# A change to a kernel

A Trainium2 kernel in raw Bass. Each change is traced through the code before it is run; then its result is given, and at the end why.

## The inputs

The reference program's inputs, by name, type and shape:

~~~text
x: float32 [64, 32, 256]
cond_2048: float32 [64, 256]
L0_cond_W_ih: float32 [256, 768]
L0_cond_W_hh: float32 [256, 768]
L0_cond_b_ih: float32 [768]
L0_cond_b_hh: float32 [768]
L0_attn_Wq: float32 [2048, 256]
L0_attn_Wk: float32 [2048, 256]
L0_attn_Wv: float32 [2048, 256]
L0_attn_Wo: float32 [256, 2048]
L0_attn_gq: float32 [128]
L0_attn_gk: float32 [128]
L0_cond2_b: float32 [256]
L0_ffn_w_gate: float32 [1024, 256]
L0_ffn_w_up: float32 [1024, 256]
L0_ffn_w_down: float32 [256, 1024]
L0_ffn_ln_weight: float32 [1024]
L1_cond_W_emb: float32 [256, 512]
L1_cond_b_emb: float32 [512]
L1_cond_g_norm: float32 [256]
L1_cond_W_qkv: float32 [256, 768]
L1_cond_g_q: float32 [16]
L1_cond_g_k: float32 [16]
L1_cond_W_out: float32 [256, 256]
L1_attn_gamma: float32 [256]
L1_attn_Wq: float32 [256, 2048]
L1_attn_Wkv: float32 [256, 256]
L1_attn_Wo: float32 [2048, 256]
L1_ffn_w_fc: float32 [1024, 256]
L1_ffn_w_proj: float32 [256, 1024]
~~~

## The kernel

This version passes the check below. Parts that the changes do not touch are left out, as marked.

~~~python
from contextlib import ExitStack
import numpy as np
import concourse.bass as bass
from concourse import mybir
F32 = mybir.dt.float32
BF16 = mybir.dt.bfloat16
I32 = mybir.dt.int32
ALU = mybir.AluOpType
ACT = mybir.ActivationFunctionType
AX = mybir.AxisListType
P = 128
B, T, D = 64, 32, 256
KD = D // P
H, HD = 16, 128
CD = 16
F = 1024
# ... lines 17 to 22 left out
NA = 8
BA = B // NA
TA = BA * T
GA = TA // P
HU = H // 2
UNITS = 2 * NA
HT = 4
QK_TILES = GA * 2 * HU // HT
V_TILES = GA * HU // HT
TILES = QK_TILES + V_TILES
PAIRS = GA * HU // HT
BLK = 64
NBLK = 2 * F * D // BLK // P
QMAX = 15
SHRINKS = np.linspace(0.4, 1.0, 16)
NS = len(SHRINKS)
PIECES = 8
# ... lines 40 to 47 stand in the diff
W5_PARTS = (0, 4), (4, 7), (7, 8)
class Tally:
    def __init__(self, sem, per_trip):
        self.sem, self.per_trip, self.n = sem, per_trip, 0
    def raised_by(self, ins):
        self.n += 1
        ins.then_inc(self.sem, 1)
        return ins
    def at(self, trip, n):
        return trip * self.per_trip + n
    def end_trip(self):
        assert self.n == self.per_trip, (self.sem, self.n, self.per_trip)
        self.n = 0
def layers(nc, io, out):
    with ExitStack() as ctx:
        def sb(name, shape, dt=F32):
            return ctx.enter_context(nc.sbuf_tensor(name, shape, dt))
# ... lines 65 to 75 left out
        shrink_tab = sb("shrink_tab", [P, 2, NS])
# ... lines 77 to 85 left out
        ffn_mem = sb("ffn_mem", [P, 4 * F])
        gate_q = ffn_mem[:, 0:F].bitcast(BF16).rearrange("p (k n) -> p k n", k=KD)
        up_q = ffn_mem[:, F:2 * F].bitcast(BF16).rearrange("p (k n) -> p k n", k=KD)
        down_q = ffn_mem[:, 2 * F:3 * F].bitcast(BF16).rearrange("p (k n) -> p k n", k=KF)
        ln_row = ffn_mem[:, 3 * F:4 * F]
        fc_t = ffn_mem[:, 0:2 * F].rearrange("p (k n) -> p k n", k=KD)
        proj_t = ffn_mem[:, 2 * F:4 * F].rearrange("p (k n) -> p k n", k=KF)
# ... lines 93 to 113 left out
        gates = carve(gru_mem, 4 * B).rearrange("p (m b) -> p m b", m=4)
        keep = carve(gru_mem, 2 * B).rearrange("p (m b) -> p m b", m=2)
        fresh = carve(gru_mem, 2 * B).rearrange("p (m b) -> p m b", m=2)
        h_pad = carve(gru_mem, 2 * KD * 2 * B).rearrange("p (u k n) -> p u k n", u=2, k=KD)
        carve_at[0] = 0
        bias_rows = x_res[0:2].rearrange("p g d -> p (g d)")[:, 0:3 * D]
        bias_pick = stats[0:2, 0:3 * P].rearrange("p (j n) -> p j n", j=3)
        cand = probs_t[:, 0, :].rearrange("p (m b) -> p m b", m=2)
        w_emb = sb("w_emb", [P, KD * 2 * D])
        raw = gru_mem[:, 4096:6144], gru_mem[:, 6144:8192], work[:, 10752:12800]
        abs_sums = stats[:, 440:443]
        w5 = work[:, 0:NBLK * BLK]
        w5_tmp = work[:, 4096:4096 + 3 * 6 * PC].rearrange("p (u j n) -> p u j n", u=3, j=6)
        w5_scaled = [[ffn_mem[:, j * PC:(j + 1) * PC] for j in range(4)],
                     [probs_t[:, 1 + 4 * j:5 + 4 * j, :].rearrange("p e n -> p (e n)") for j in range(3)] + [w5_tmp[:, 1, 5, :]],
                     [ffn_mem[:, j * PC:(j + 1) * PC] for j in range(4)]]
        w5_abs = ffn_mem[:, 2048:2048 + PC]
# ... lines 131 to 138 stand in the diff
            return ap.unsqueeze(2).broadcast_to([P, PB, BLK])
        hc = work[:, 0:512].rearrange("p (k n) -> p k n", k=KD)
        qk_raw = work[:, 512:4608].rearrange("p (g s n) -> p g s n", g=GA, s=2)
        v_tok = work[:, 4608:6656].rearrange("p (g n) -> p g n", g=GA)
        qk_t = work[:, 6656:8704].rearrange("p (u s h n) -> p u s h n", u=2, s=2, h=HT)
        sq = work[:, 8704:9728].rearrange("p (u n) -> p u n", u=2)
        att = work[:, 10240:10752].rearrange("p (e j) -> p e j", j=T)
        att_t = work[:, 9728:10240].rearrange("p (e j) -> p e j", j=T)
        o_t = gru_mem[:, 0:H * TA].rearrange("p (h n) -> p h n", h=H)
        qk_ms = stats[:, 0:32]
        qk_r = stats[:, 32:64]
        qk_tmp = stats[:, 128:160]
        row_max = stats[:, 64:80]
        row_sum = stats[:, 80:96]
        x_t = work[:, 10752:11264].rearrange("p (k n) -> p k n", k=KD)
        y_t = work[:, 11264:11776].rearrange("p (k n) -> p k n", k=KD)
        y_tok = work[:, 11776:12288].rearrange("p (g n) -> p g n", g=GA)
# ... lines 156 to 193 left out
        k_rot = work[:, 9728:10240].rearrange("p (s n) -> p s n", s=2)
        v1 = sb("v1", [P, GA, GB, HD])
        p1_t = work[:, 10496:11520].rearrange("p (g n) -> p g n", g=GA)
        r_att = work[:, 11520:12544].rearrange("p (g e j) -> p g e j", g=GA, j=T)
        q_cos = gru_mem[:, 0:4096].rearrange("p (h n) -> p h n", h=H)
        q_sin = gru_mem[:, 4096:8192].rearrange("p (h n) -> p h n", h=H)
        w5_back = gru_mem[:, 0:NBLK * BLK]
        x3_buf = work[:, 12544:13056].rearrange("p (g n) -> p g n", g=GA)
        h2_t = h_all[:, 0, 1:T + 1, :].rearrange("p t b -> p (t b)").rearrange("p (f n) -> p f n", f=KF)
        states = h_all[:, 1, 1:T + 1, :].rearrange("p t b -> p (t b)")
        x3_t = states[:, 0:512].rearrange("p (k n) -> p k n", k=KD)
        y3_t = states[:, 512:1024].rearrange("p (k n) -> p k n", k=KD)
        relu = states[:, 1024:1536].rearrange("p (u n) -> p u n", u=2)
        k_tmp = states[:, 1536:2048].rearrange("p (s n) -> p s n", s=2)
        const_in, gru_in, steps_in, emb_in, raw_in, w5_in, wqk_in, wvo_in, x_in, x2_out = \
            (sem(n) for n in ("const_in", "gru_in", "steps_in", "emb_in", "raw_in", "w5_in", "wqk_in", "wvo_in", "x_in",
                                      "x2_out"))
# ... lines 211 to 220 stand in the diff
        h_on, h_kept, rz_sum, cand_sum, rz_on, cand_on, cand_in, carry_on = \
            (tally(n, k) for n, k in (("h_on", 1), ("h_kept", 1), ("rz_sum", 1), ("cand_sum", 1), ("rz_on", 1),
                                      ("cand_on", 1), ("cand_in", 2), ("carry_on", 3)))
        hc_on = tally("hc_on", KD)
        proj_sum, proj_kept, sq_on, ss_on, kn_on, turned, t_on, s_sum, s_on, z_on, e_on, p_on, pt_on, \
            pv_sum, ot_on = \
            (tally(n, k) for n, k in (
                ("proj_sum", TILES), ("proj_kept", TILES), ("sq_on", QK_TILES), ("ss_on", QK_TILES), ("kn_on", GA), ("turned", PAIRS), ("t_on", PAIRS), ("s_sum", PAIRS), ("s_on", PAIRS),
                ("z_on", 1), ("e_on", 1), ("p_on", 1), ("pt_on", 1), ("pv_sum", PAIRS), ("ot_on", PAIRS)))
        soft_step, norm_step = tally("soft_step", 6), tally("norm_step", 12)
        wo_sum, x1_on, x1_turned, xt_on, conv_on, y_turned, ytok_on, yq_on, yq_turned, yqt_on, gu_sum, sil_on, hid_on, \
            hss_on, hidw_on, hms_on, hr_on, hq_on, hq_turned, hqt_on, down_sum, x2_on, ffn_step = \
            (tally(n, k) for n, k in (
                ("wo_sum", GA), ("x1_on", GA), ("x1_turned", 1), ("xt_on", 1), ("conv_on", 2 * T), ("y_turned", 1),
                ("ytok_on", 1), ("yq_on", 1), ("yq_turned", 1), ("yqt_on", 1), ("gu_sum", 4 * GA), ("sil_on", 2 * GA),
                ("hid_on", 2 * GA), ("hss_on", GA), ("hidw_on", GA), ("hms_on", GA), ("hr_on", GA), ("hq_on", GA),
                ("hq_turned", GA), ("hqt_on", GA), ("down_sum", GA), ("x2_on", GA), ("ffn_step", 5 + 5 * GA)))
# ... lines 238 to 264 left out
        @block.sync
        def _(sp):
            for dst, src in ((bias_rows, io["gru_bias"]), (bias_pick, io["bias_pick"]), (w_ih, io["W_ih"]),
                             (x_steps[:, :, 0:4 * B], io["x_steps"][:, :, 0:4 * B])):
                sp.dma_start(dst, src).then_inc(gru_in, 16)
            sp.dma_start(w5, io["w5"]).then_inc(w5_in, 16)
            sp.dma_start(x_steps[:, :, 4 * B:], io["x_steps"][:, :, 4 * B:])\
                .then_inc(steps_in, 16)
            for dst, src in ((ident[:], "ident"), (trig[:], "trig"), (cols[:, 0:12], "cols"), (ln_row, "ln_row"),
                             (gqk_row[:], "gqk_row"), (shrink_tab[:], "shrinks")):
                sp.dma_start(dst, io[src]).then_inc(const_in, 16)
            sp.dma_start(w_emb[:], io["W_emb"]).then_inc(emb_in, 16)
            for j, src in enumerate(("Wq", "Wk")):
                sp.dma_start(w_big[:, j, :], io[src]).then_inc(wqk_in, 16)
            for j, src in ((2, "Wv"), (3, "Wo")):
                sp.dma_start(w_big[:, j, :], io[src]).then_inc(wvo_in, 16)
# ... lines 281 to 287 stand in the diff
            for dst, src in zip(raw, ("w_gate", "w_up", "w_down")):
                sp.dma_start(dst, io[src]).then_inc(raw_in, 16)
            sp.dma_start(x_in_buf, io["x_tok"][:, 0:GA, :]).then_inc(x_in, 16)
            with sp.Fori(0, NA - 1) as c:
                sp.wait_ge(x1_on.sem, GA * c + GA)
                sp.dma_start(x_in_buf, io["x_tok"][:, bass.ds(GA * c + GA, GA), :]).then_inc(x_in, 16)
                sp.wait_ge(x2_on.sem, GA * c + GA)
                sp.dma_start(out[:, bass.ds(GA * c, GA), :], x1).then_inc(x2_out, 16)
            sp.wait_ge(proj_sum.sem, UNITS * TILES)
            for dst, src in ((wq1, "Wq1"), (wo1, "Wo1"), (w_qkv, "W_qkv"), (w_out, "W_out"), (w_kv, "W_kv")):
                sp.dma_start(dst, io[src]).then_inc(wb_in, 16)
            sp.wait_ge(x1_on.sem, NA * GA)
            sp.wait_ge(x2_out, (NA - 1) * 16)
            sp.dma_start(x_c, out[:, 0:GA, :]).then_inc(xc_in, 16)
            sp.dma_start(eye_pad, io["eye_pad"]).then_inc(eye_in, 16)
            sp.wait_ge(w5_out, 16 * len(W5_PARTS))
            sp.dma_start(w5_back, w5_dram).then_inc(w5_again, 16)
            sp.wait_ge(x2_on.sem, GA * NA)
            sp.dma_start(out[:, GA * (NA - 1):GA * NA, :], x1).then_inc(y_out, 16)
            sp.wait_ge(y_out, 16)
            sp.dma_start(x_r, out[:, 0:GA, :]).then_inc(xr_in, 16)
            def load_c(c):
                sp.wait_ge(xn_on.sem, c)
                sp.dma_start(x_c, out[:, bass.ds(c * GA, GA), :]).then_inc(xc_in, 16)
            def load_r(c):
                sp.wait_ge(x3_on.sem, c * GA)
                sp.dma_start(x_r, out[:, bass.ds(c * GA, GA), :]).then_inc(xr_in, 16)
            def store(c):
                sp.wait_ge(y_on.sem, c + 1)
                sp.dma_start(out[:, bass.ds(c * GA, GA), :], y_buf).then_inc(y_out, 16)
# ... lines 318 to 320 left out
            with sp.Fori(0, NA - 4) as c:
# ... lines 322 to 328 left out
            sp.wait_ge(y_out, (NA + 1) * 16)
        @block.tensor
        def _(pe):
            def input_part(pair, u, rows):
# ... lines 333 to 339 left out
                for m in rows:
                    dst = rz(u)[:, m] if m < 4 else nin(u)[:, m - 4]
                    for k in range(KD):
                        pe.matmul(dst, w_ih[:, k, m * P:(m + 1) * P], x_steps[:, k, bass.ds(pair * 2 * B, 2 * B)],
# ... lines 344 to 356 left out
            with pe.Fori(0, T // 4 - 1) as two_pairs:
# ... lines 358 to 380 left out
            def tile(j, index, parity, g, h0):
                if not (isinstance(index, int) and index < 2):
                    pe.wait_ge(proj_kept.sem, index - 1)
                for k in range(KD):
                    at = k * H * HD + h0 * HD
                    mm = pe.matmul(bank(parity), hc[:, k, g * P:(g + 1) * P], w_big[:, j, at:at + HT * HD],
# ... lines 387 to 395 left out
            def turn(unit, n, first):
                g, half = n // 2, n % 2
                pe.wait_ge(kn_on.sem, unit * GA + g + 1)
                if not (first and n == 0):
                    pe.wait_ge(t_on.sem, unit * PAIRS + n)
                for s in range(2):
                    for h in range(HT):
                        at = (half * HT + h) * HD
                        mm = pe.transpose(bank(2 + s)[:, h * P:(h + 1) * P], qk_raw[:, g, s, at:at + HD], ident[:])
                mm.then_inc(turned.sem, 1)
            def scores(unit, n, first):
# ... lines 407 to 409 left out
                elif not first:
# ... lines 411 to 456 left out
            def chunk(i, attend, ffn, more):
                c = i - 1
                first = isinstance(i, int) and i == 0
                if attend:
                    for n in range(PAIRS):
                        turn(2 * i, n, first)
                        qk_tiles(2 * i + 1, 1, (2 * n,))
                        scores(2 * i, n, first)
                        qk_tiles(2 * i + 1, 1, (2 * n + 1,))
                if ffn:
                    pe.wait_ge(ot_on.sem, PAIRS * 2 * i)
                    if not (isinstance(c, int) and c == 0):
# ... lines 469 to 472 left out
                if first:
# ... lines 474 to 540 left out
            with pe.Fori(0, NA - 2) as last:
                chunk(last + 1, True, True, True)
# ... lines 543 to 585 left out
            def q_heads(c, heads):
                for h in heads:
                    if h == 2:
                        pe.wait_ge(v1_on.sem, c + 1)
                    elif h == 3:
                        pe.wait_ge(kr_on.sem, c + 1)
                    elif h >= 4:
# ... lines 593 to 633 left out
            def turn_rows(c):
                pe.wait_ge(xn_on.sem, c + 1)
                if not (isinstance(c, int) and c == 0):
# ... lines 637 to 721 left out
                                           start=(f == 0), stop=(f == KF - 1))
                    mm.then_inc(pj_sum.sem, 1)
            pe.wait_ge(w_out_on.sem, 1)
            pe.wait_ge(wb_in, 16 * 5)
            pe.wait_ge(pads_on.sem, 3)
            turn_rows(0)
            chunk1(-1, True, False, False, True)
            turn_w5()
            chunk1(0, True, True, False, True)
            with pe.Fori(0, NA - 3) as last:
                chunk1(last + 1, True, True, True, True)
            chunk1(NA - 2, True, True, True, False)
            chunk1(NA - 1, False, True, True, False)
            chunk1(NA, False, False, True, False)
        @block.scalar
        def _(act):
# ... lines 738 to 744 stand in the diff
                    act.wait_ge(rz_sum.sem, t + 1)
                    act.activation(gates, rz(u)[:, :, s, :], ACT.Tanh, scale=0.5).then_inc(rz_on.sem, 1)
                    if step:
                        scaled(quad, step - 1, 0, 2)
                    elif not first:
# ... lines 750 to 765 stand in the diff
                        act.wait_ge(shr_pre.sem, quad + 1)
                    if not (isinstance(quad, int) and quad == 0):
                        act.wait_ge(shr_err.sem, 3 * quad + g - 2)
                for j, n in list(enumerate(GROUPS[g]))[begin:end]:
                    act.activation(w5_tmp[:, g, j, :], w5_abs, ACT.Identity, bias=magic_col[:],
# ... lines 771 to 788 stand in the diff
            def keep_tile(dst, index, parity):
                act.wait_ge(proj_sum.sem, index + 1)
                act.activation(dst, bank(parity), ACT.Copy).then_inc(proj_kept.sem, 1)
            def keep_qk(unit, first, tiles):
                for n in tiles:
                    g, j, half = n // 4, n // 2 % 2, n % 2
                    if not first:
                        act.wait_ge(turned.sem, unit * PAIRS - PAIRS + 2 * g + half + 1)
                    if first and n < len(W5_PARTS) * 3 and n % 3 == 0:
                        act.wait_ge(w5_out, 16 * (n // 3 + 1))
                    keep_tile(qk_raw[:, g, j, half * 512:(half + 1) * 512], unit * TILES + n, n % 2)
            def keep_v(unit, first, tiles):
                for n in tiles:
                    if not first and n == 0:
                        act.wait_ge(pv_sum.sem, unit * PAIRS)
                    keep_tile(v_tok[:, n // 2, n % 2 * 512:(n % 2 + 1) * 512], unit * TILES + QK_TILES + n, n % 2)
            def take_scores(unit, n):
                act.wait_ge(s_sum.sem, unit * PAIRS + n + 1)
                if not (isinstance(unit, int) and unit == 0) and n == 0:
# ... lines 808 to 845 left out
            def chunk(i, attend, ffn, more):
                c = i - 1
                first = isinstance(i, int) and i == 0
                if attend:
# ... lines 850 to 855 left out
                    if first:
                        act.wait_ge(raw_in, 16 * 3)
                        for j, dst in enumerate((gate_q, up_q, down_q)):
                            raw_sum_on.raised_by(act.activation(dst.rearrange("p a b -> p (a b)"), raw[j], ACT.Abs,
                                                                accum_out=abs_sums[:, j:j + 1]))
                    if not first:
# ... lines 862 to 914 left out
            with act.Fori(0, NA - 2) as last:
                chunk(last + 1, True, True, True)
# ... lines 917 to 930 left out
            def row_squares(c):
                act.wait_ge(xc_in, 16 * c + 16)
                for g in range(GA):
                    if not (isinstance(c, int) and c == 0 and g == 0):
# ... lines 935 to 943 left out
            def take_cond_scores(c, g, half):
                act.wait_ge(cs_sum.sem, 2 * GA * c + 2 * g + half + 1)
                if half == 0 and not (isinstance(c, int) and c == 0):
# ... lines 947 to 955 left out
            def keep_cond_outputs(c, g):
                act.wait_ge(cpv_sum.sem, GA * c + g + 1)
                if not (isinstance(c, int) and c == 0 and g == 0):
# ... lines 959 to 963 left out
            def keep_rot_outputs(c, g):
                if g == 0 and not (isinstance(c, int) and c == 0):
# ... lines 966 to 1023 left out
                if prep:
                    row_squares(i + 2)
                if ffn:
                    relus(ni)
            act.wait_ge(pads_on.sem, 3)
            row_squares(0)
            chunk1(-1, True, False, False, True)
            keep_w5()
            chunk1(0, True, True, False, True)
            with act.Fori(0, NA - 3) as last:
                chunk1(last + 1, True, True, True, True)
            chunk1(NA - 2, True, True, True, False)
            chunk1(NA - 1, False, True, True, False)
            chunk1(NA, False, False, True, False)
        @block.gpsimd
        def _(pool):
            const_on.raised_by(pool.memset(ones[:], 1.0))
# ... lines 1041 to 1047 stand in the diff
                    pool.wait_ge(h_on.sem, t + 2)
                    pool.tensor_tensor(h_all[:, :, bass.ds(t + 1, 1), :],
                                       h_pad[:, 1 - s, :, (1 - s) * B:(2 - s) * B].unsqueeze(2),
                                       ones[:, 0:KD * B].rearrange("p (k o b) -> p k o b", k=KD, o=1), ALU.mult)\
# ... lines 1052 to 1073 stand in the diff
                    pool.tensor_copy(hc[:, k, :].rearrange("p (b t) -> p b t", t=T),
                                     h_all[:, k, 1:T + 1, bass.ds(i * BA, BA)].rearrange("p t b -> p b t"))\
                        .then_inc(hc_on.sem, 1)
            def squares(unit, tiles):
                for n in tiles:
                    g, j, half = n // 4, n // 2 % 2, n % 2
                    pool.wait_ge(proj_kept.sem, unit * TILES + n + 1)
                    if not (isinstance(unit, int) and unit == 0 and n < 2):
                        pool.wait_ge(ss_on.sem, unit * QK_TILES + n - 1)
                    part = qk_raw[:, g, j, half * 512:(half + 1) * 512]
                    pool.tensor_tensor(sq[:, n % 2, :], part, part, ALU.mult).then_inc(sq_on.sem, 1)
            def spread(unit, first, squared):
                pool.wait_ge(p_on.sem, unit + 1)
                pool.wait_ge(sq_on.sem, squared)
                if first:
                    pool.wait_ge(pads_on.sem, 1)
                else:
                    pool.wait_ge(pv_sum.sem, unit * PAIRS)
# ... lines 1092 to 1105 left out
            def chunk(i, attend, ffn, more):
                first = isinstance(i, int) and i == 0
                if attend:
                    squares(2 * i + 1, range(QK_TILES))
                    spread(2 * i, first, (2 * i + 2) * QK_TILES)
                if more:
                    pool.wait_ge(proj_sum.sem, (2 * i + 2) * TILES)
                    chunk_in(i + 1)
                    squares(2 * i + 2, range(0, 6))
                if attend:
                    spread(2 * i + 1, False, (2 * i + 2) * QK_TILES + (6 if more else 0))
                if ffn:
                    weigh(i - 1, 0)
                if more:
                    squares(2 * i + 2, range(6, QK_TILES))
                if ffn:
                    hidden_rms(i - 1, 0)
                    weigh(i - 1, 1)
                    hidden_rms(i - 1, 1)
# ... lines 1125 to 1130 stand in the diff
            chunk(0, True, False, True)
            with pool.Fori(0, NA - 2) as last:
                chunk(last + 1, True, True, True)
            chunk(NA - 1, True, True, False)
            chunk(NA, False, True, False)
            pool.wait_ge(x2_on.sem, NA * GA)
            pads_on.raised_by(pool.memset(c_pad, 0.0))
            pads_on.raised_by(pool.memset(c_v, 0.0))
            pads_on.raised_by(pool.memset(v1[:], 0.0))
            def row_rms(c):
                pool.wait_ge(xms_on.sem, c + 1)
                pool.tensor_tensor(x_rms, x_ms, minus_half[:, 0:GA], ALU.pow).then_inc(xr_on.sem, 1)
            def cond_squares(c):
                for g in range(GA):
                    pool.wait_ge(cqkv_kept.sem, 3 * c + 2 * g + 1)
                    pool.tensor_tensor(c_sq[:, g, :], c_qk[:, g, :], c_qk[:, g, :], ALU.mult).then_inc(csq_on.sem, 1)
            def relu_squares(c):
# ... lines 1148 to 1163 left out
            with pool.Fori(0, NA - 3) as last:
                chunk1(last + 1, True, True, True, True)
# ... lines 1166 to 1169 left out
        def _(dve):
            def link(ins, step=prep_step, trip=0, fill=None):
                step.raised_by(ins)
                if fill is not None:
                    next(fill, None)
                dve.wait_ge(step.sem, step.at(trip, step.n))
# ... lines 1176 to 1187 left out
                            dve.wait_ge(conv_on.sem, 2 * T * c + KD * lag + k - 1)
                            ins = dve.scalar_tensor_tensor(dst[:, :, lag:], src[:, :, :T - lag], tap,
                                                           dst[:, :, lag:], ALU.mult, ALU.add)
                        ins.then_inc(conv_on.sem, 1)
            def rsqrt(link_up, y, x, tmp):
                link_up(dve.tensor_scalar(tmp.bitcast(I32), x.bitcast(I32), 1, None, ALU.logical_shift_right))
                link_up(dve.tensor_scalar(y.bitcast(I32), tmp.bitcast(I32), -1.0, float(0x5f3759df), ALU.mult, ALU.add))
                for _ in range(3):
                    link_up(dve.tensor_tensor(tmp, y, y, ALU.mult))
                    link_up(dve.scalar_tensor_tensor(tmp, tmp, -0.5, x, ALU.mult, ALU.mult))
                    link_up(dve.scalar_tensor_tensor(y, tmp, 1.5, y, ALU.add, ALU.mult))
            def per_row(ap, n):
                return ap.unsqueeze(2).broadcast_to([ap.shape[0], ap.shape[1], n])
            dve.wait_ge(gru_in, 16 * 6)
            dve.wait_ge(h_kept.sem, 1)
            dve.tensor_copy(h_pad[:, 0, :, 0:B], taps).then_inc(h_on.sem, 1)
            def piece_in(quad):
# ... lines 1205 to 1222 stand in the diff
                piece, base = w5[:, bass.ds(quad * PC, PC)], bases[:, bass.ds(quad * PB, PB)]
                dve.wait_ge(shr_err.sem, 3 * quad + 3)
                slink(dve.tensor_tensor(err, err, shrinks_sq.unsqueeze(2).broadcast_to([P, NS, PB]), ALU.mult))
                slink(dve.tensor_reduce(best_err, err.rearrange("p s b -> p b s"), AX.X, ALU.min))
                slink(dve.tensor_tensor(pick, err, best_err.unsqueeze(1).broadcast_to([P, NS, PB]), ALU.is_gt))
# ... lines 1228 to 1239 stand in the diff
                dve.wait_ge(sq_act.sem, 3 * quad + g + 1)
                dve.tensor_reduce(err[:, GROUPS[g][0]:GROUPS[g][-1] + 1, :].rearrange("p s b -> p (s b)"),
                                  blocks(w5_tmp[:, g, 0:len(GROUPS[g]), :].rearrange("p j n -> p (j n)")),
                                  AX.X, ALU.add).then_inc(shr_err.sem, 1)
            def round_off(quad, g):
                tmp = w5_tmp[:, g, 0:len(GROUPS[g]), :]
# ... lines 1246 to 1252 stand in the diff
            def recurrence(quad, first, last):
                for step in range(4):
                    u, s = step // 2, step % 2
                    t = 4 * quad + step
                    h_old = h_pad[:, s, :, s * B:(s + 1) * B]
                    h_new = h_pad[:, 1 - s, :, (1 - s) * B:(2 - s) * B]
                    dve.wait_ge(cand_sum.sem, t + 1)
                    dve.wait_ge(rz_on.sem, t + 1)
                    dve.scalar_tensor_tensor(cand, gates[:, 0:2], 1.0, nhid(u)[:, :, s, :], ALU.add, ALU.mult)\
                        .then_inc(cand_in.sem, 1)
                    dve.wait_ge(cand_in.sem, 2 * t + 1)
                    dve.scalar_tensor_tensor(cand, cand, 0.5, nin(u)[:, :, s, :], ALU.mult, ALU.add)\
                        .then_inc(cand_in.sem, 1)
                    dve.scalar_tensor_tensor(keep, gates[:, 2:4], 1.0, h_old, ALU.add, ALU.mult).then_inc(carry_on.sem, 1)
                    dve.tensor_scalar(fresh, gates[:, 2:4], -0.5, 0.5, ALU.mult, ALU.add).then_inc(carry_on.sem, 1)
                    dve.wait_ge(cand_on.sem, t + 1)
                    dve.wait_ge(carry_on.sem, 3 * t + 2)
                    dve.tensor_tensor(fresh, fresh, cand, ALU.mult).then_inc(carry_on.sem, 1)
                    dve.wait_ge(carry_on.sem, 3 * t + 3)
                    if not (first and step == 0):
                        dve.wait_ge(h_kept.sem, t)
                    dve.scalar_tensor_tensor(h_new, keep, 0.5, fresh, ALU.mult, ALU.add).then_inc(h_on.sem, 1)
                    if step == 0:
# ... lines 1276 to 1282 stand in the diff
                            piece_in(quad + 1)
                    else:
                        if step == 1 and not first:
                            errors(quad - 1, 2)
                        round_off(quad, step - 1)
# ... lines 1288 to 1295 stand in the diff
            with dve.Fori(0, T // 4 - 2) as before:
                recurrence(before + 1, False, False)
            recurrence(T // 4 - 1, False, True)
            errors(T // 4 - 1, 1)
            errors(T // 4 - 1, 2)
            piece_out(T // 4 - 1)
            dve.wait_ge(h_kept.sem, T + 1)
            dve.wait_ge(h_on.sem, T + 1)
            dve.wait_ge(film_sum.sem, 1)
            for m in range(4):
                src = bank(5)[:, m * B:(m + 1) * B]
                if m < KD:
                    link(dve.tensor_scalar(film[:, 0, m, :], src, cols[:, BE0 + m:BE0 + m + 1], 1.0, ALU.add, ALU.add))
                    film_on.raised_by(dve.tensor_scalar(film[:, 0, m, :], film[:, 0, m, :],
                                                        cols[:, GN0 + m:GN0 + m + 1], None, ALU.mult))
                else:
# ... lines 1312 to 1317 left out
            def ternary():
                dve.wait_ge(raw_sum_all.sem, 1)
                link(dve.tensor_scalar(cols[:, WM0:WM0 + 3], bank(7)[:, 0:3], 1.0 / (F * D), 1e-5, ALU.mult, ALU.max))
                link(dve.reciprocal(cols[:, WM0 + 3:WM0 + 6], cols[:, WM0:WM0 + 3]))
                for j, dst in enumerate((gate_q, up_q, down_q)):
# ... lines 1323 to 1325 left out
            def sums(unit, tiles):
                for n in tiles:
                    g, j, half = n // 4, n // 2 % 2, n % 2
                    dve.wait_ge(sq_on.sem, unit * QK_TILES + n + 1)
                    at = (2 * g + j) * HU + half * HT
                    dve.tensor_reduce(qk_ms[:, at:at + HT], sq[:, n % 2, :].rearrange("p (h d) -> p h d", d=HD),
# ... lines 1332 to 1339 left out
            def normalise_k(unit):
                for g in range(GA):
                    part = qk_raw[:, g, 1, :].rearrange("p (h d) -> p h d", d=HD)
                    at = (2 * g + 1) * HU
                    dve.tensor_tensor(part, part, per_row(qk_r[:, at:at + HU], HD), ALU.mult).then_inc(kn_on.sem, 1)
# ... lines 1345 to 1354 left out
            def soft_out(unit, first):
# ... lines 1356 to 1359 left out
                ulink(dve.reciprocal(row_sum, row_sum))
                ulink(dve.tensor_tensor(att, att, per_row(row_sum, T), ALU.mult))
                soft_step.end_trip()
                if not first:
                    dve.wait_ge(pt_on.sem, unit)
                dve.transpose(att_t.rearrange("p e j -> p (e j)"), att.rearrange("p e j -> p (e j)")).then_inc(p_on.sem, 1)
            def quantise_y(c, flink):
# ... lines 1367 to 1369 left out
                flink(dve.reciprocal(y_scale, y_max))
# ... lines 1371 to 1388 left out
            def quantise_hidden(c, g, flink):
# ... lines 1390 to 1395 left out
                flink(dve.reciprocal(h_rc, h_max))
# ... lines 1397 to 1402 left out
            def chunk(i, attend, ffn, more):
                c = i - 1
                first = isinstance(i, int) and i == 0
                def flink(ins):
                    link(ins, ffn_step, c)
                if attend:
# ... lines 1409 to 1411 left out
                    soft_out(2 * i, first)
                    normalise_k(2 * i + 1)
                if first:
                    ternary()
                if ffn:
                    dve.wait_ge(x_in, 16 * c + 16)
                    if not (isinstance(c, int) and c == 0):
# ... lines 1419 to 1452 left out
            with dve.Fori(0, NA - 2) as last:
                chunk(last + 1, True, True, True)
# ... lines 1455 to 1471 left out
            def film_rows(c, clink):
                def of_sequence(j, k):
                    return film[:, j, k, bass.ds(c * BA, BA)].unsqueeze(2).broadcast_to([P, BA, T])
# ... lines 1475 to 1490 left out
            def cond_norm(c, g, clink):
                part = c_qk[:, g, :].rearrange("p (e d) -> p e d", d=CD)
                clink(dve.tensor_tensor(c_pad[:, g, :, 0:CD], part, per_row(c_r[:, 32 * g:32 * g + 32], CD), ALU.mult))
# ... lines 1494 to 1499 left out
            def cond_soft_out(c, g, clink):
                dve.wait_ge(ce_on.sem, GA * c + g + 1)
                clink(dve.tensor_reduce(c_sum, c_att[:, g], AX.X, ALU.add))
                clink(dve.reciprocal(c_sum, c_sum))
                clink(dve.tensor_tensor(c_att[:, g], c_att[:, g], per_row(c_sum, T), ALU.mult))
                if not (isinstance(c, int) and c == 0 and g == 0):
# ... lines 1506 to 1527 left out
            def turn_k(c, rlink):
                dve.wait_ge(kv_sum.sem, 2 * c + 1)
                for j, tabs in enumerate(((cos_k, sin_k2), (sin_k, cos_k2))):
# ... lines 1531 to 1545 left out
            def rot_soft_in(c, g, rlink):
                att1 = r_att[:, g]
                dve.wait_ge(sc_sum.sem, GA * c + g + 1)
                if not (isinstance(c, int) and c == 0):
# ... lines 1550 to 1555 left out
            def rot_soft_out(c, g, rlink):
# ... lines 1557 to 1559 left out
                rlink(dve.reciprocal(r_sum, r_sum))
# ... lines 1561 to 1627 left out
            with dve.Fori(0, NA - 3) as last:
                chunk1(last + 1, True, True, True, True)
# ... lines 1630 to 1641 left out
def host_layouts(inp):
# ... lines 1643 to 1657 left out
    step = np.zeros((2, 3, 2 * B), np.float32)
    step[0, 0], step[1, 0], step[0, 1], step[1, 2] = 1, 1, 1, 1
    return {
# ... lines 1661 to 1666 left out
        "bias_pick": step,
# ... lines 1668 to 1682 left out
        "w5": np.concatenate([flat(rows(a["L1_ffn_w_fc"])), flat(rows(a["L1_ffn_w_proj"]))], 1),
# ... lines 1684 to 1701 left out
~~~

## The check

Each version is built for the chip and then run in the instruction-level simulator with its race detector on. The run must end, and the outputs must be finite and agree with the reference within bounds. A version can fail by a data race, a semaphore race, a deadlock, NaN or inf, wrong values, a read of memory that it has not written, or a refusal by the build. The simulator fills memory that was never written with NaN and refuses most reads of bytes that still belong to an earlier tile.

## Change 1, to the kernel above

~~~diff
--- before.py
+++ after.py
@@ -40,8 +40,9 @@
 PC = NBLK * BLK // PIECES
 PB = NBLK // PIECES
 GROUPS = (range(0, 6), range(6, 11), range(11, 16))
-BY_DVE = 2
-REST = NS - len(GROUPS) * BY_DVE
+BY_DVE = (2, 1, 1)
+REST_END = [sum(len(GROUPS[i]) - BY_DVE[i] for i in range(g + 1)) for g in range(len(GROUPS))]
+REST = REST_END[-1]
 MAGIC = 12582912.0
 NEG = -1e30
 INT8 = 127.0
@@ -131,8 +132,8 @@
         err = ffn_mem[:, 2560:2560 + NS * PB].rearrange("p (s b) -> p s b", s=NS)
         pick = ffn_mem[:, 2688:2688 + NS * PB].rearrange("p (s b) -> p s b", s=NS)
         bases = ffn_mem[:, 2816:2816 + NBLK * BLK // PC * PB]
-        amax, base, inv_base, best_err, best_shr, scale5 = \
-            (ffn_mem[:, 2880 + PB * j:2880 + PB * (j + 1)] for j in range(6))
+        amax, base, inv_base, best_err, best_shr, inv_shr, scale5 = \
+            (ffn_mem[:, 2880 + PB * j:2880 + PB * (j + 1)] for j in range(7))
         def blocks(ap):
             return ap.rearrange("p (b e) -> p b e", e=BLK)
         def per_block(ap):
@@ -211,10 +212,11 @@
         const_on = tally("const_on", 0)
         raw_sum_on, raw_sum_all, prep_step = tally("raw_sum_on", 0), tally("raw_sum_all", 0), tally("prep_step", 0)
         ternary_on = tally("ternary_on", 0)
-        shr_pre, shr_raised, shr_cut, shr_scaled, rest_dve, rest_pool, sq_pool, sq_act, shr_err, in_step, out_step = \
+        shr_pre, shr_raised, shr_cut, shr_scaled, rest_dve, rest_pool, sq_pool, sq_act, w5_based, w5_on, shr_err, \
+            in_step, out_step = \
             (tally(n, k) for n, k in (("shr_pre", 1), ("shr_raised", NS), ("shr_cut", 3), ("shr_scaled", REST),
-                                      ("rest_dve", 3), ("rest_pool", REST), ("sq_pool", 3), ("sq_act", 3),
-                                      ("shr_err", 3), ("in_step", 5), ("out_step", 11)))
+                                      ("rest_dve", 3), ("rest_pool", REST), ("sq_pool", 3), ("sq_act", 3), ("w5_based", 1), ("w5_on", 1),
+                                      ("shr_err", 3), ("in_step", 4), ("out_step", 10)))
         w5_turned, w5_kept = tally("w5_turned", 0), tally("w5_kept", 0)
         w5_out, w5_again = sem("w5_out"), sem("w5_again")
         film_sum, film_on = tally("film_sum", 0), tally("film_on", 0)
@@ -281,7 +283,7 @@
             for n, (begin, end) in enumerate(W5_PARTS):
                 if n:
                     sp.wait_ge(w5_out, 16 * n)
-                sp.wait_ge(out_step.sem, out_step.at(end, 0))
+                sp.wait_ge(w5_on.sem, end)
                 sp.dma_start(w5_dram[:, begin * PC:end * PC], w5[:, begin * PC:end * PC]).then_inc(w5_out, 16)
             sp.wait_ge(h_on.sem, T + 1)
             sp.wait_ge(h_kept.sem, T + 1)
@@ -738,7 +740,7 @@
             for dst, src in ((w_hh, "W_hh"), (taps, "condT")):
                 act.dma_start(dst, io[src]).then_inc(gru_in, 16)
             act.wait_ge(const_on.sem, 3)
-            def recurrence(quad, first):
+            def recurrence(quad, first, last):
                 for step in range(4):
                     u, s = step // 2, step % 2
                     t = 4 * quad + step
@@ -750,16 +752,26 @@
                         raised(quad, 0, 0, 2)
                     act.wait_ge(cand_in.sem, 2 * t + 2)
                     act.activation(cand, cand, ACT.Tanh).then_inc(cand_on.sem, 1)
+                    if step == 0 and first:
+                        absolute(0)
                     if step:
                         scaled(quad, step - 1, 2, NS)
                     else:
                         raised(quad, 0, 0 if first else 2, NS)
+                    if step in (1, 2):
+                        raised(quad, step, 0, NS)
                     if step >= 2:
                         squares(quad, step - 2)
                     elif step == 0 and not first:
                         squares(quad - 1, 2)
-                    if step in (1, 2):
-                        raised(quad, step, 0, NS)
+                    if step == 3 and not last:
+                        absolute(quad + 1)
+            def absolute(quad):
+                act.wait_ge(w5_based.sem, quad + 1)
+                if not (isinstance(quad, int) and quad == 0):
+                    act.wait_ge(shr_scaled.sem, quad * REST)
+                    act.wait_ge(rest_dve.sem, 3 * quad)
+                act.activation(w5_abs, w5[:, bass.ds(quad * PC, PC)], ACT.Abs).then_inc(shr_pre.sem, 1)
             def raised(quad, g, begin, end):
                 if begin == 0:
                     if g == 0:
@@ -771,18 +783,18 @@
                                    scale=float(1.0 / SHRINKS[n])).then_inc(shr_raised.sem, 1)
             def scaled(quad, g, begin, end):
                 if begin == 0 and not (isinstance(quad, int) and quad == 0 and g < 2):
-                    before = (quad - 1) * REST + REST if g == 0 else quad * REST + GROUPS[g - 1][0] - BY_DVE * (g - 1)
-                    act.wait_ge(rest_pool.sem, before)
-                for j, n in list(enumerate(GROUPS[g][BY_DVE:]))[begin:end]:
+                    act.wait_ge(rest_pool.sem, quad * REST + (0, REST_END[0] - REST, REST_END[0])[g])
+                for j, n in list(enumerate(GROUPS[g][BY_DVE[g]:]))[begin:end]:
                     act.activation(w5_scaled[g][j], w5_abs, ACT.Copy, scale=float(1.0 / SHRINKS[n]))\
                         .then_inc(shr_scaled.sem, 1)
             def squares(quad, g):
-                part = w5_tmp[:, g, BY_DVE:len(GROUPS[g]), :]
-                act.wait_ge(rest_pool.sem, quad * REST + GROUPS[g][-1] + 1 - BY_DVE * (g + 1))
+                part = w5_tmp[:, g, BY_DVE[g]:len(GROUPS[g]), :]
+                act.wait_ge(rest_pool.sem, quad * REST + REST_END[g])
                 act.activation(part, part, ACT.Square).then_inc(sq_act.sem, 1)
-            recurrence(0, True)
-            with act.Fori(0, T // 4 - 1) as last:
-                recurrence(last + 1, False)
+            recurrence(0, True, False)
+            with act.Fori(0, T // 4 - 2) as before:
+                recurrence(before + 1, False, False)
+            recurrence(T // 4 - 1, False, True)
             squares(T // 4 - 1, 2)
             act.wait_ge(const_in, 16 * 6)
             const_on.raised_by(act.activation(ident_bf[:], ident[:], ACT.Copy))
@@ -1041,7 +1053,7 @@
             const_on.raised_by(pool.memset(minus_half[:], -0.5))
             const_on.raised_by(pool.memset(magic_col[:], MAGIC))
             pool.memset(h_pad, 0.0).then_inc(h_kept.sem, 1)
-            def recurrence(quad):
+            def recurrence(quad, first, last):
                 for step in range(4):
                     s = step % 2
                     t = 4 * quad + step
@@ -1052,22 +1064,39 @@
                         .then_inc(h_kept.sem, 1)
                     if step >= 2:
                         squared(quad, step - 2)
-                    elif step == 0 and not (isinstance(quad, int) and quad == 0):
-                        squared(quad - 1, 2)
+                    elif step == 0:
+                        if first:
+                            times_base(0)
+                        else:
+                            squared(quad - 1, 2)
+                        if not last:
+                            times_base(quad + 1)
                     if step:
                         g = step - 1
                         pool.wait_ge(shr_cut.sem, 3 * quad + g + 1)
-                        for j, n in enumerate(GROUPS[g][BY_DVE:]):
-                            tmp = w5_tmp[:, g, BY_DVE + j, :]
-                            pool.wait_ge(shr_scaled.sem, quad * REST + n - BY_DVE * (g + 1) + 1)
+                        rest = len(GROUPS[g]) - BY_DVE[g]
+                        for j in range(rest):
+                            tmp = w5_tmp[:, g, BY_DVE[g] + j, :]
+                            pool.wait_ge(shr_scaled.sem, quad * REST + REST_END[g] - rest + j + 1)
                             pool.tensor_tensor(tmp, tmp, w5_scaled[g][j], ALU.subtract).then_inc(rest_pool.sem, 1)
+                    if step == 3 and not first:
+                        times_scale(quad - 1)
+            def times_base(quad):
+                piece = w5[:, bass.ds(quad * PC, PC)]
+                pool.wait_ge(in_step.sem, in_step.at(quad + 1, 0))
+                pool.tensor_tensor(blocks(piece), blocks(piece), per_block(inv_base), ALU.mult).then_inc(w5_based.sem, 1)
+            def times_scale(quad):
+                piece = w5[:, bass.ds(quad * PC, PC)]
+                pool.wait_ge(out_step.sem, out_step.at(quad + 1, 0))
+                pool.tensor_tensor(blocks(piece), blocks(piece), per_block(scale5), ALU.mult).then_inc(w5_on.sem, 1)
             def squared(quad, g):
-                part = w5_tmp[:, g, 0:BY_DVE, :]
+                part = w5_tmp[:, g, 0:BY_DVE[g], :]
                 pool.wait_ge(rest_dve.sem, 3 * quad + g + 1)
                 pool.tensor_tensor(part, part, part, ALU.mult).then_inc(sq_pool.sem, 1)
-            recurrence(0)
-            with pool.Fori(0, T // 4 - 1) as last:
-                recurrence(last + 1)
+            recurrence(0, True, False)
+            with pool.Fori(0, T // 4 - 2) as before:
+                recurrence(before + 1, False, False)
+            recurrence(T // 4 - 1, False, True)
             squared(T // 4 - 1, 2)
             def chunk_in(i):
                 for k in range(KD):
@@ -1125,6 +1154,7 @@
             pool.wait_ge(h_kept.sem, T + 1)
             pool.wait_ge(w5_out, 16)
             chunk_in(0)
+            times_scale(T // 4 - 1)
             pool.memset(probs_t[:], 0.0).then_inc(pads_on.sem, 1)
             pool.wait_ge(shr_err.sem, 3 * (T // 4) - 1)
             squares(0, range(QK_TILES))
@@ -1205,18 +1235,13 @@
                 def slink(ins):
                     link(ins, in_step, quad)
                 piece, kept_base = w5[:, bass.ds(quad * PC, PC)], bases[:, bass.ds(quad * PB, PB)]
+                if not (isinstance(quad, int) and quad == 0):
+                    dve.wait_ge(w5_based.sem, quad)
                 slink(dve.tensor_reduce(amax, blocks(piece), AX.X, ALU.max, apply_absolute_value=True))
                 in_step.raised_by(dve.tensor_scalar(kept_base, amax, 1e-8, 1.0 / QMAX, ALU.max, ALU.mult))
                 slink(dve.tensor_scalar(base, amax, 1e-8, 1.0 / QMAX, ALU.max, ALU.mult))
                 slink(dve.reciprocal(inv_base, base))
-                slink(dve.tensor_tensor(blocks(piece), blocks(piece), per_block(inv_base), ALU.mult))
                 in_step.end_trip()
-            def absolute(quad):
-                piece = w5[:, bass.ds(quad * PC, PC)]
-                if not (isinstance(quad, int) and quad == 0):
-                    dve.wait_ge(shr_scaled.sem, quad * REST)
-                    dve.wait_ge(rest_dve.sem, 3 * quad)
-                dve.scalar_tensor_tensor(w5_abs, piece, -1.0, piece, ALU.mult, ALU.max).then_inc(shr_pre.sem, 1)
             def piece_out(quad):
                 def slink(ins):
                     link(ins, out_step, quad)
@@ -1228,12 +1253,11 @@
                 slink(dve.scalar_tensor_tensor(pick, pick, 2.0, shrinks.unsqueeze(2).broadcast_to([P, NS, PB]),
                                                ALU.mult, ALU.add))
                 slink(dve.tensor_reduce(best_shr, pick.rearrange("p s b -> p b s"), AX.X, ALU.min))
-                slink(dve.reciprocal(inv_base, best_shr))
+                slink(dve.reciprocal(inv_shr, best_shr))
                 slink(dve.tensor_tensor(scale5, best_shr, base, ALU.mult))
-                slink(dve.tensor_tensor(blocks(piece), blocks(piece), per_block(inv_base), ALU.mult))
+                slink(dve.tensor_tensor(blocks(piece), blocks(piece), per_block(inv_shr), ALU.mult))
                 slink(dve.tensor_scalar(piece, piece, float(QMAX), -float(QMAX), ALU.min, ALU.max))
                 slink(dve.tensor_scalar(piece, piece, MAGIC, MAGIC, ALU.add, ALU.subtract))
-                slink(dve.tensor_tensor(blocks(piece), blocks(piece), per_block(scale5), ALU.mult))
                 out_step.end_trip()
             def errors(quad, g):
                 dve.wait_ge(sq_pool.sem, 3 * quad + g + 1)
@@ -1246,7 +1270,7 @@
                 dve.wait_ge(shr_raised.sem, quad * NS + GROUPS[g][-1] + 1)
                 dve.tensor_scalar(tmp, tmp, MAGIC + QMAX, MAGIC, ALU.min, ALU.subtract).then_inc(shr_cut.sem, 1)
                 dve.wait_ge(shr_cut.sem, 3 * quad + g + 1)
-                for j, n in enumerate(GROUPS[g][:BY_DVE]):
+                for j, n in enumerate(GROUPS[g][:BY_DVE[g]]):
                     tmp = w5_tmp[:, g, j, :]
                     ins = dve.scalar_tensor_tensor(tmp, w5_abs, -float(1.0 / SHRINKS[n]), tmp, ALU.mult, ALU.add)
                 ins.then_inc(rest_dve.sem, 1)
@@ -1276,7 +1300,6 @@
                         if first:
                             dve.wait_ge(w5_in, 16)
                             piece_in(0)
-                            absolute(0)
                         else:
                             errors(quad - 1, 1)
                         if not last:
@@ -1288,8 +1311,6 @@
                         if step == 2 and not first:
                             piece_out(quad - 1)
                         if step == 3:
-                            if not last:
-                                absolute(quad + 1)
                             errors(quad, 0)
             recurrence(0, True, False)
             dve.wait_ge(const_in, 16 * 6)
~~~

### Trace

1. Hunks in order.
 - Constants: `BY_DVE = (2, 1, 1)`, so `REST_END = [4, 8, 12]` and `REST = 12`.
 - `ffn_mem` scratch: `inv_shr` is inserted as slot 5, `scale5` moves to slot 6.
 - Semaphores: `w5_based` and `w5_on` are new; `in_step` goes 5 to 4, `out_step` 11 to 10.
 - SP store waits on `w5_on`.
 - ACT: `absolute` arrives from DVE, `raised` moves before `squares`, new thresholds in `scaled` and `squares`, loop split into first/middle/last.
 - Pool: `times_base`, `times_scale`, new group counts, same split; `times_scale(7)` follows `chunk_in(0)`.
 - DVE: the `inv_base` multiply, `absolute` and the `scale5` multiply leave; `piece_in` waits on `w5_based`; one or two rest tiles per group.

2. Sizes. `NBLK = 64`, `PC = 512`, `PB = 8`. `bases` is 2816:2880; seven slots of 8 give 2880:2936. `ln_row` starts at 3072, so nothing overlaps. Each group now has four rest tiles. `w5_scaled[1]` has three `probs_t` slices (elements 1 to 12, `cand` being element 0) plus `w5_tmp[:, 1, 5, :]`. Group 1 has five tiles, slots 0 to 4, so slot 5 is free of `raised`, `squares` and `errors`. `w5_scaled[2]` has four entries. No index runs out.

3. Tallies. `piece_in` raises reduce, kept_base, base, reciprocal: 4. `piece_out` raises err, best_err, pick, pick stt, best_shr, inv_shr, scale5, multiply, clamp, magic: 10. Both match `end_trip`. Scaled and pool subtractions are 12 per trip each. Pool waits `quad * REST + REST_END[g] - rest + j + 1`: for g=1, 4+j+1, the fifth to eighth scale. Matches.

4. Does the `scaled` threshold protect its buffers? For g=0 it is `12*quad`: group 2 of the previous piece, sharing columns 0:2048, is consumed. For g=2 it is `12*quad+4`: group 0 of this piece is consumed. For g=1 it is `12*quad-8`, i.e. `12*(quad-1)+4`, yet the old readers of `w5_scaled[1]` end at `12*(quad-1)+8`. Taken alone this is too weak. However ACT ran `scaled(quad, 0, 0, 2)` at step 1, whose wait for `12*quad` stands before the step 2 writes in the same stream. For quad 0 there is no earlier reader. The gap is closed by that earlier wait.

5. `inv_base`. DVE trip 0: `piece_in(0)` brings `in_step` to 4. Pool, after its copy at `h_on >= 2`, waits 4 and multiplies, `w5_based` = 1. `piece_in(1)` waits `w5_based >= 1` before any write, then `in_step` = 8 admits `times_base(1)`. Middle trip quad=3: `piece_in(4)` waits 4, raised by `times_base(3)` in trip 2. Quad 7 has no `piece_in` and no `times_base`. Both the overwrite and the read are ordered, with no cycle. `piece_out` uses `inv_shr`, so it cannot spoil the `inv_base` that Pool may still be reading.

6. `w5_abs`. `absolute(0)` waits `w5_based >= 1`; Pool needs `h_on >= 2`, DVE needs `cand_on`, and ACT issued that tanh just before. No cycle. `absolute(quad+1)` in step 3 waits `w5_based >= quad+2` (Pool step 0), `shr_scaled >= 12*(quad+1)` (just issued) and `rest_dve >= 3*(quad+1)`. The last comes from DVE `round_off(quad, 2)`, which needs `shr_raised` from ACT step 2 and the step 3 tanh, both issued earlier. DVE's old readers are finished. The next reader, `raised`, has `act.wait_ge(shr_pre.sem, quad + 1)`, so the same-engine read-after-write is waited for. DVE reads `w5_abs` only after `shr_raised`, which follows that wait.

7. Does moving `raised` ahead of `squares` block? Step 2, quad q: `raised(q, 2)` waits `shr_err >= 3q`, i.e. `errors(q-1, 2)` in DVE step 1. That needs `squares(q-1, 2)` from ACT step 0 and `squared(q-1, 2)` from Pool step 0, both earlier in their streams. Step 1 waits `3q-1`, `errors(q-1, 1)` in DVE step 0, fed by step 3 of the previous trip. No cycle.

8. `scale5` reuse. Pool reads it in `times_scale(q)` at the end of step 3 of trip q+1, after `out_step >= 10*(q+1)` from DVE step 2. DVE rewrites it in `piece_out(q+1)`, after `errors(q+1, 2)` waited for `squared(q+1, 2)` in Pool step 0 of trip q+2. The Trainium skill (GPSIMD Engine Reference) says each Q7 core starts the next instruction once its own share is done and completion needs all eight; the later instruction's completion therefore covers the older read. For the tail, `squared(7, 2)` comes after `times_scale(6)`. Closed.

9. Cross-core staleness on Pool: does a new Pool multiply read what another core wrote in the preceding instruction? Pieces and scales lie on each core's own partitions, and their inputs come from DVE through waits. Operands are fp32 SBUF with a step-0 broadcast, no PSUM. ACT `Abs` over fp32 SBUF is plain. Legal.

10. Store count. `times_scale(quad-1)` runs in trips 1 to 7, giving `w5_on` = 7; the tail gives 8. Parts wait 4, 7, 8. Pool waits `w5_out >= 16` first, which needs only 4, so no deadlock. `chunk_in(0)` writes `hc`, work 0:512, piece 0, already stored; `times_scale(7)` touches 3584:4096. `out_step` = 80 comes from DVE's tail, which waits for `squared(7, 2)` and ACT `squares(7, 2)`, both before any projection work.

11. Could later data overwrite piece 7 or `scale5`? ACT `keep_qk` n=6 writes 3584:4096 after `w5_out >= 48`, hence after `w5_on` 8. `down_q` covers 2048:3072, including `scale5`; its first writer is the ACT `Abs` after `raw_in`. SP issues those loads after its wait for `w5_on` 8. DVE `ternary` waits for `raw_sum_all` behind that. `raw[2]` overlaps `w5_tmp` group 2, finished by `errors(7, 2)` before `piece_out(7)`. `memset(probs_t)` follows Pool's own reads, which its wait for `h_kept` T + 1 covers. Ordered.

12. DVE reads in `piece_out` of the piece Pool scaled: `w5_based`, then ACT Abs, `shr_pre`, `shr_raised`, `shr_err` form the chain. The removed DVE waits guarded only `w5_abs`, whose writer is now ACT and carries both. ACT and Pool loop bounds now match DVE's `Fori(0, T // 4 - 2)`: trips 1 to 6, then 7.

13. Weighing. Every count matches and every new handoff has a wait. The riskiest access is Pool's read of `scale5` against the next `piece_out`, closed by the `sq_pool` wait in `errors`; next is the weak g=1 threshold, covered by the g=0 wait. The total of semaphores is partly left out; the change adds two. The forecast is a pass.

Verdict before the run: it passes the check (chance of passing: 90 in 100).

### Result

The version passed the check.

## Why change 1 passed

A near version failed with a data race:

~~~text
RaceCondition: Single-core race (core 0)
WRITE(ffn_mem) without proper synchronization with prior op READ(ffn_mem) which is Pool instruction #11, but this WRITE is only synchronized with Pool instructions through #8.
Prior Instruction I-4382 :  PL TensorTensor wait:S[in_step]>=4 out=[dt.float32@work_set:[[13312, 128], [1, 512]]] in=[dt.float32@work_set:[[13312, 128], [1, 512]], dt.float32@ffn_mem_set+2896:[[4096, 128], [1, 8], [0, 64]]] op=AluOpType.mult  update:S[w5_based]++1
Current Instruction I-5128 : DVE Reciprocal wait:S[in_step]>=7 out=[dt.float32@ffn_mem_set+2896:[[4096, 128], [1, 8]]] in=[dt.float32@ffn_mem_set+2888:[[4096, 128], [1, 8]]]  update:S[in_step]++1
~~~

From that version to this one:

~~~diff
--- before.py
+++ after.py
@@ -759,10 +759,10 @@
                     else:
                         raised(quad, 0, 0 if first else 2, NS)
+                    if step in (1, 2):
+                        raised(quad, step, 0, NS)
                     if step >= 2:
                         squares(quad, step - 2)
                     elif step == 0 and not first:
                         squares(quad - 1, 2)
-                    if step in (1, 2):
-                        raised(quad, step, 0, NS)
                     if step == 3 and not last:
                         absolute(quad + 1)
@@ -1099,5 +1099,4 @@
             recurrence(T // 4 - 1, False, True)
             squared(T // 4 - 1, 2)
-            times_scale(T // 4 - 1)
             def chunk_in(i):
                 for k in range(KD):
@@ -1156,4 +1155,5 @@
             pool.wait_ge(w5_out, 16)
             chunk_in(0)
+            times_scale(T // 4 - 1)
             pool.memset(probs_t[:], 0.0).then_inc(pads_on.sem, 1)
             pool.wait_ge(shr_err.sem, 3 * (T // 4) - 1)
@@ -1236,4 +1236,6 @@
                     link(ins, in_step, quad)
                 piece, kept_base = w5[:, bass.ds(quad * PC, PC)], bases[:, bass.ds(quad * PB, PB)]
+                if not (isinstance(quad, int) and quad == 0):
+                    dve.wait_ge(w5_based.sem, quad)
                 slink(dve.tensor_reduce(amax, blocks(piece), AX.X, ALU.max, apply_absolute_value=True))
                 in_step.raised_by(dve.tensor_scalar(kept_base, amax, 1e-8, 1.0 / QMAX, ALU.max, ALU.mult))
~~~

`times_base(0)` on Pool reads `inv_base`, one 8-column slot at `ffn_mem` 2896:2904, while DVE refills that slot for piece 1 in the same trip. The multiply was formerly a DVE instruction; moving it to Pool made this a cross-engine write-after-read.

The passing version orders it with `dve.wait_ge(w5_based.sem, quad)` at the head of `piece_in`. `piece_in(1)` waits for 1, which only `times_base(0)` raises, so the reciprocal cannot overwrite `inv_base` early. The wait makes no cycle: Pool's `times_base(0)` needs `h_on` 2 and `in_step` 4, both raised by DVE before `piece_in(1)`.

The near version lacks that wait. Its message names the pair: Pool I-4382, waiting `in_step>=4` and reading `ffn_mem_set+2896`, against DVE Reciprocal I-5128, waiting `in_step>=7` and writing the same bytes. The 7 is `piece_in(1)` after 4 + 3 raises. Those `in_step` raises come from DVE itself and prove nothing about Pool; the message says the write was synchronised only through Pool #8, while the read is #11.

The rule, from the message: a write needs proper synchronisation with a prior read by another engine. The other three hunks make two moves, of `raised` and of `times_scale(T // 4 - 1)`, and do not touch this pair.

The trace in hindsight. The forecast was right. Step 5 decided it: it names the overwrite of `inv_base`, the wait on `w5_based` and the absence of a cycle.

Step 9 is false in "their inputs come from DVE through waits": for `times_base` the piece was written by `sp.dma_start(w5, io["w5"])`, and DVE only passes on the `w5_in` wait; `inv_base` alone comes from DVE.

Step 13 ranks `scale5` riskiest, though the near run shows `inv_base` was the exposed slot.

The pass settles, for the simulator, the weak g=1 threshold of step 4 (12*quad-8 against readers ending at 12*quad-4) and the `scale5` reuse of step 8. Chip behaviour: not run. No deciding step rested on left-out lines.

To carry over. When a multiply moves from the engine that refills its one-slot scale to another engine, check that the next refill waits for the moved reader's own semaphore or for one raised by a later compute instruction of the reader's engine (as with `scale5` in step 8), since the writer's own step counts do not cover that read.
